# A change to a kernel

A Trainium2 kernel in raw Bass. Each change is traced through the code before it is run; then its result is given, and at the end why.

## The inputs

From the reference program:

~~~python
kernel_name = 'mk_seq_preln_d2_jaxref_r4_711fb6'
~~~

The reference program's inputs, by name, type and shape:

~~~text
L0_attn_x: float32 [4, 1024, 256]
L0_attn_W_attn: float32 [256, 768]
L0_attn_b_attn: float32 [768]
L0_attn_W_proj: float32 [256, 256]
L0_attn_b_proj: float32 [256]
L0_ffn_wqkv: float32 [2, 256, 1536]
L0_ffn_q_scale: float32 [2, 64]
L0_ffn_k_scale: float32 [2, 64]
L0_ffn_wo: float32 [2, 512, 256]
L0_ffn_ln_g: float32 [2, 256]
L0_ffn_ln_b: float32 [2, 256]
L0_ffn_w1: float32 [2, 256, 1364]
L0_ffn_b1: float32 [2, 1364]
L0_ffn_w2: float32 [2, 682, 256]
L0_ffn_b2: float32 [2, 256]
L1_attn_W_in: float32 [256, 1024]
L1_attn_conv_w: float32 [4, 512]
L1_attn_conv_b: float32 [512]
L1_attn_W_x: float32 [512, 48]
L1_attn_W_dt: float32 [16, 512]
L1_attn_b_dt: float32 [512]
L1_attn_A_log: float32 [512, 16]
L1_attn_D: float32 [512]
L1_attn_W_out: float32 [512, 256]
L1_ffn_w_router: float32 [256, 32]
L1_ffn_w_gate: float32 [32, 256, 256]
L1_ffn_w_up: float32 [32, 256, 256]
L1_ffn_w_down: float32 [32, 256, 256]
~~~

## The kernel

This version passes the check below. Parts that the changes do not touch are left out, as marked.

~~~python
from contextlib import ExitStack
import numpy as np
import concourse.bass as bass
from concourse import mybir
from concourse.alu_op_type import AluOpType as ALU
ACT = mybir.ActivationFunctionType
AX = mybir.AxisListType
F32 = mybir.dt.float32
BF16 = mybir.dt.bfloat16
I32 = mybir.dt.int32
U32 = mybir.dt.uint32
P = 128
SEQS, SEQ, DIM = 4, 1024, 256
# ... lines 14 to 20 left out
HEADS, HD = 16, 16
GROUPS = 4
GH = HEADS // GROUPS
GW = GH * HD
NEG = -1e30
class Count:
    def __init__(self, sem, n, unroll=2, ahead=2):
        self.sem, self.n, self.unroll, self.ahead = sem, n, unroll, ahead
    def prime(self, eng):
        eng.sem_inc(self.sem, self.n * self.ahead)
    def of(self, i, u, k):
        return i * (self.unroll * self.n) + ((self.ahead + u) * self.n + k)
    def ago(self, i, u, d):
        return self.of(i, u, (1 - d) * self.n)
class Transfers:
    def __init__(self, even, odd, n):
        self.sems, self.n = (even, odd), 16 * n
    def prime(self, eng):
        for sem in self.sems:
            eng.sem_inc(sem, self.n)
    def done(self, i, u, k=None):
        return self.sems[u], i * self.n + (self.n + (self.n if k is None else 16 * k))
    def before(self, i, u):
        return self.sems[u], i * self.n + self.n
class Pool_:
# ... lines 46 to 51 left out
    def sb(self, name, shape, dt=F32):
        return self.ctx.enter_context(self.nc.sbuf_tensor(f"{self.tag}_{name}", shape, dt))
    def ps(self, name, shape, dt=F32):
        return self.ctx.enter_context(self.nc.psum_tensor(f"{self.tag}_{name}", shape, dt))
    def sem(self, name):
        self.sems.append(self.nc.alloc_semaphore(f"{self.tag}_{name}"))
        return self.sems[-1]
    def transfers(self, name, n=1):
        return Transfers(self.sem(name + "_even"), self.sem(name + "_odd"), n)
    def count(self, name, n, unroll=2, ahead=2):
        return Count(self.sem(name), n, unroll, ahead)
# ... lines 63 to 81 left out
def start_of(eng, i, u, size, n=2):
    first = i * (n * size) + u * size
    return first if isinstance(i, int) else eng.snap(first)
# ... lines 85 to 91 left out
class Gate:
    def __init__(self, sp, passed):
        self.sp, self.passed = sp, passed
    def wait_ge(self, sem, value):
        self.sp.wait_ge(sem, value)
        self.sp.sem_inc(self.passed, 1)
# ... lines 98 to 127 left out
def phase_qkv(nc, T):
    with ExitStack() as ctx:
        a = Pool_(nc, ctx, "A")
        ident = a.sb("ident", [P, P])
# ... lines 132 to 145 left out
        x_loaded = a.transfers("x_loaded")
# ... lines 147 to 154 left out
        qk_stored = a.transfers("qk_stored", 12)
        v_stored = a.transfers("v_stored", GROUPS)
# ... lines 157 to 159 left out
        def _(sp):
# ... lines 161 to 163 left out
            sp.dma_start(ident[:, :], T["ident"][:, :]).then_inc(w_loaded, 16)
# ... lines 165 to 174 left out
            def store(i, u):
# ... lines 176 to 183 left out
                for g in range(GROUPS):
                    sp.dma_start(T["v"][bass.ds(seq * (GROUPS * SEQ) + g * SEQ + u * CHUNK, CHUNK), :]
# ... lines 186 to 188 left out
            for u in range(2):
                gate.wait_ge(*qk_stored.done(pairs - 1, u))
                gate.wait_ge(*v_stored.done(pairs - 1, u))
        @block.vector
        def _(dve):
# ... lines 194 to 198 left out
            def first(i, u):
                dve.wait_ge(*x_loaded.done(i, u))
                norm.statistics(nc, dve, x[:, u, :, :], u)
                norm.inverse(nc, dve, i, u)
                dve.wait_ge(turned.sem, turned.ago(i, u, 2))
                for t in range(CT):
                    last = norm.normalise(nc, xn[:, u, t, :], x[:, u, t, :], u, t)
                last.then_inc(xn_ready.sem, 1)
# ... lines 207 to 229 left out
        def _(act):
# ... lines 231 to 236 left out
            def first(i, u):
                norm.deviation(nc, act, i, u)
                act.wait_ge(turned.sem, turned.of(i, u, 1))
                act.wait_ge(product.sem, product.ago(i, u, 2))
                nc.scalar.copy(xT[:, u, :, :], pT[:, u, :, :]).then_inc(xT_ready.sem, 1)
            def second(i, u):
# ... lines 243 to 246 left out
                    nc.scalar.activation(qk[:, u, m, :], pO[:, m, :], ACT.Identity, bias=bias_qk[:, m:m + 1])
                    last = nc.scalar.activation(parts[:, u, 0, m, :], pO[:, m, :], ACT.Identity,
                                                bias=bias_qk[:, m:m + 1])
                    last.then_inc(qk_out.sem, 1)
                act.drain()
                act.sem_inc(part_ready.sem, 1)
            skewed(act, pairs, first, second)
        @block.tensor
        def _(pe):
            turned.prime(pe)
            product.prime(pe)
            pe.wait_ge(w_loaded, 64)
            def first(i, u):
                pe.wait_ge(xn_ready.sem, xn_ready.of(i, u, 1))
                pe.wait_ge(xT_ready.sem, xT_ready.ago(i, u, 2))
                for k in range(KD):
                    for t in range(CT):
                        last = nc.tensor.transpose(pT[:, u, k, t * P:(t + 1) * P], xn[:, u, t, k * P:(k + 1) * P],
                                                   ident[:, :])
                last.then_inc(turned.sem, 1)
            def second(i, u):
                pe.wait_ge(xT_ready.sem, xT_ready.of(i, u, 1))
                for m in range(4):
                    if m < 2:
                        pe.wait_ge(v_out.sem, v_out.of(i, u, m - 1))
                    else:
                        pe.wait_ge(qk_out.sem, qk_out.of(i, u, m - 3))
                    for k in range(KD):
                        last = nc.tensor.matmul(pO[:, m, :], w[:, k, m * P:(m + 1) * P], xT[:, u, k, :],
                                                start=k == 0, stop=k == KD - 1)
                    last.then_inc(product.sem, 1)
                for j in range(2):
                    pe.wait_ge(qk_out.sem, qk_out.of(i, u, j + 1))
                    for t in range(2):
                        for k in range(KD):
                            last = nc.tensor.matmul(pO[:, j, t * DIM:(t + 1) * DIM],
                                                    xT[:, u, k, (2 * j + t) * P:(2 * j + t + 1) * P],
                                                    w[:, k, 2 * DIM:3 * DIM], start=k == 0, stop=k == KD - 1)
                    last.then_inc(product.sem, 1)
            skewed(pe, pairs, first, second)
# ... lines 287 to 295 stand in the diff
    middle = 512 * (np.arange(8) // 4) + 256
    centre = (4 * middle[:, None] * slope.reshape(GROUPS, 1, GH)).reshape(GROUPS, 1, 32)
    key = np.arange(P)[:, None] + 128 * (np.arange(8) - 4)[None] - 256
    key_bias = (key[None, :, :, None] * slope.reshape(GROUPS, 1, 1, GH)).reshape(GROUPS * P, 32)
    future = np.where(np.arange(P)[None] > np.arange(P)[:, None], NEG, 0.0).astype(np.float32)
    spread = np.zeros((P, P), np.float32)
# ... lines 302 to 308 stand in the diff
    with ExitStack() as ctx:
        a = Pool_(nc, ctx, "B")
        QB = SEQ // P
        max_units = [(qb, kc, h) for qb in range(QB) for kc in range(1 + qb // 4) for h in range(GH)]
        exp_units = [(Q, kb, hp) for Q in range(2) for kb in range(4 * Q + 4) for hp in range(2)]
        NM, NE = len(max_units), len(exp_units)
        HALF = 8
        ident = a.sb("ident", [P, P])
        ident_b = a.sb("ident_b", [P, P], BF16)
        future = a.sb("future", [P, 2, P])
        future_b = a.sb("future_b", [P, 2, P], BF16)
# ... lines 320 to 327 stand in the diff
        key_bias = a.sb("key_bias", [P, 2, 8, GH])
        part_max = a.sb("part_max", [P, 2, 2, QB, GH])
        row_max = a.sb("row_max", [P, QB * GH])
        minus_max = a.sb("minus_max", [P, QB, GH])
        shift = a.sb("shift", [P, 2, QB, P], BF16)
        probs = a.sb("probs", [P, 3, 2, 512])
        y = a.sb("y", [P, 2, 512])
        inv = a.sb("inv", [P, 2, 512])
        yn = a.sb("yn", [P, 2, 512])
        p_max = a.ps("p_max", [P, 2, 512])
# ... lines 338 to 348 stand in the diff
        misc_full = a.count("misc_full", 4)
        misc_read = a.count("misc_read", 4)
        scored_T = a.count("scored_T", NE)
        exped = a.count("exped", NE)
        weighted = a.count("weighted", NE)
        y_out = a.count("y_out", 2)
        yn_ready = a.count("yn_ready", 2)
# ... lines 356 to 361 stand in the diff
        def _(sp):
            gate = Gate(sp, a.sem("passed"))
# ... lines 364 to 376 stand in the diff
                gate.wait_ge(weighted.sem, weighted.ago(i, u, 2))
                sem = loaded.sems[u]
                for n, (q_part, k_part) in enumerate(((0, 0), (0, 1), (1, 0), (1, 1), (0, 2), (2, 0))):
# ... lines 380 to 387 stand in the diff
                             ).then_inc(sem, 16)
                sp.dma_start(key_bias[:, u, :, :].rearrange("p a b -> p (a b)"), T["key_bias"][bass.ds(r128, P), :]
                             ).then_inc(sem, 16)
            def store(i, u):
                r64 = start_of(sp, i, u, GW)
                for Q in range(2):
                    gate.wait_ge(yn_ready.sem, yn_ready.of(i, u, Q + 1))
                    for h in range(GH):
                        sp.dma_start(T["yT"][bass.ds(r64 + HD * h, HD), 512 * Q:512 * Q + 512],
                                     yn[32 * h:32 * h + HD, Q, :]).then_inc(stored[Q].sem, 16)
            early(sp, pairs, load, store)
            for Q in range(2):
                sp.wait_ge(stored[Q].sem, stored[Q].of(pairs - 1, 1, 64))
# ... lines 401 to 408 stand in the diff
            pool.drain()
            gate = Gate(pool, a.sem("pool_passed"))
# ... lines 411 to 420 stand in the diff
        @block.vector
        def _(dve):
            maxed.prime(dve)
            shift_ready.prime(dve)
            misc_read.prime(dve)
            yn_ready.prime(dve)
            dve.wait_ge(fixed, FIXED)
            nc.vector.tensor_copy(ident_b[:, :], ident[:, :])
            nc.vector.memset(shift[:, :, :, :], 0.0)
            nc.vector.memset(part_max[:, :, 1, :, :], 4.0 * NEG)
            nc.vector.tensor_copy(future_b[:, :, :], future[:, :, :]).then_inc(cast, 1)
            dve.drain()
            def maxima(i, u, n):
                qb, kc, h = max_units[n]
                dve.wait_ge(scored.sem, scored.of(i, u, n + 1))
                keys = min(512, (qb + 1) * P - 512 * kc)
                nc.vector.reduce_max(part_max[:, u, kc, qb, h:h + 1], p_max[:, n % 2, 0:keys],
                                     AX.X).then_inc(maxed.sem, 1)
            def shifts(i, u):
                dve.drain()
                dve.wait_ge(*loaded.done(i, u))
                nc.vector.tensor_tensor(row_max[:, :], part_max[:, u, 0, :, :].rearrange("p a b -> p (a b)"),
                                        part_max[:, u, 1, :, :].rearrange("p a b -> p (a b)"), ALU.max)
                dve.drain()
                nc.vector.tensor_tensor(minus_max[:, :, :], centre[:, u, :].rearrange("p (a b) -> p a b", a=QB),
                                        row_max[:, :].rearrange("p (a b) -> p a b", a=QB), ALU.subtract)
                dve.drain()
                dve.wait_ge(misc_full.sem, misc_full.of(i, u, 2 - 8))
                nc.vector.tensor_copy(shift[:, u, :, 1::32], minus_max[:, :, :])
                dve.drain()
                nc.vector.tensor_tensor(shift[:, u, :, 2::32], minus_max[:, :, :], shift[:, u, :, 1::32],
                                        ALU.subtract).then_inc(shift_ready.sem, 1)
                for Q in range(2):
                    dve.wait_ge(misc_full.sem, misc_full.of(i, u, Q + 1))
                    for h in range(GH):
                        last = nc.vector.tensor_copy(q[96:P, u, h, 512 * Q:512 * Q + 512], p_misc[32 * h:32 * h + 32, :])
                    last.then_inc(misc_read.sem, 1)
            def divide(i, u, Q):
                dve.wait_ge(misc_full.sem, misc_full.of(i, u, 3 + Q))
                nc.vector.reciprocal(inv[:, Q, :], p_misc[:, :]).then_inc(misc_read.sem, 1)
                dve.drain()
                dve.wait_ge(stored[Q].sem, stored[Q].ago(i, u, 1))
                nc.vector.tensor_tensor(yn[:, Q, :], y[:, Q, :], inv[:, Q, :], ALU.mult).then_inc(yn_ready.sem, 1)
            def first(i, u):
                for n in range(NM):
                    maxima(i, u, n)
# ... lines 467 to 474 stand in the diff
                shifts(i, u)
            def second(i, u):
                divide(i, u, 0)
                divide(i, u, 1)
            woven(dve, pairs, first, both, second)
        @block.scalar
        def _(act):
            exped.prime(act)
            y_out.prime(act)
            def exps(i, u, n):
                Q, kb, hp = exp_units[n]
                skip = width(Q, kb)
                act.wait_ge(scored_T.sem, scored_T.of(i, u, n + 1))
                act.wait_ge(weighted.sem, weighted.of(i, u, n - 2))
                for e in range(2):
                    last = nc.scalar.activation(probs[:, n % 3, e, skip:512], p_exp[:, n % 2, e, skip:512], ACT.Exp,
                                                bias=key_bias[:, u, kb - 4 * Q + 4, 2 * hp + e:2 * hp + e + 1],
                                                scale=0.25)
                last.then_inc(exped.sem, 1)
            def take(i, u, Q):
                act.wait_ge(weighted.sem, weighted.of(i, u, (HALF, NE)[Q]))
                act.wait_ge(yn_ready.sem, yn_ready.of(i, u, Q - 1))
                nc.scalar.copy(y[:, Q, :], p_acc[:, :]).then_inc(y_out.sem, 1)
            def second(i, u):
                act.wait_ge(*loaded.done(i, u))
                for n in range(NE):
                    exps(i, u, n)
                    if n == HALF:
                        take(i, u, 0)
                take(i, u, 1)
            with act.Fori(0, pairs) as i:
                second(i, 0)
                second(i, 1)
        @block.tensor
        def _(pe):
            scored.prime(pe)
            misc_full.prime(pe)
            scored_T.prime(pe)
            weighted.prime(pe)
            pe.wait_ge(cast, 1)
            pe.wait_ge(fixed, FIXED)
            def score(i, u, n):
                qb, kc, h = max_units[n]
                keys = min(512, (qb + 1) * P - 512 * kc)
                own = kc == qb // 4
                pe.wait_ge(maxed.sem, maxed.of(i, u, n - 1))
                last = nc.tensor.matmul(p_max[:, n % 2, 0:keys], q[:, u, h, qb * P:(qb + 1) * P],
                                        k[:, u, h, 512 * kc:512 * kc + keys], start=True, stop=not own)
                if own:
                    last = nc.tensor.matmul(p_max[:, n % 2, keys - P:keys], ident_b[:, :], future_b[:, 0, :],
                                            start=False, stop=True)
                last.then_inc(scored.sem, 1)
            def turn(i, u):
                pe.wait_ge(shift_ready.sem, shift_ready.of(i, u, 1))
                for Q in range(2):
                    pe.wait_ge(misc_read.sem, misc_read.of(i, u, Q))
                    for t in range(4):
                        last = nc.tensor.matmul(p_misc[:, t * P:(t + 1) * P], shift[:, u, 4 * Q + t, :], ident_b[:, :],
                                                start=True, stop=True)
                    last.then_inc(misc_full.sem, 1)
            def score_T(i, u, n):
                Q, kb, hp = exp_units[n]
                skip = width(Q, kb)
                own = kb >= 4 * Q
                pe.wait_ge(exped.sem, exped.of(i, u, n - 1))
                if n == 0:
                    pe.wait_ge(misc_read.sem, misc_read.of(i, u, 2))
                for e in range(2):
                    h = 2 * hp + e
                    last = nc.tensor.matmul(p_exp[:, n % 2, e, skip:512], k[:, u, h, kb * P:(kb + 1) * P],
                                            q[:, u, h, 512 * Q + skip:512 * Q + 512], start=True, stop=not own)
                if own:
                    for e in range(2):
                        last = nc.tensor.matmul(p_exp[:, n % 2, e, skip:skip + P], ident_b[:, :], future_b[:, 1, :],
                                                start=False, stop=True)
                last.then_inc(scored_T.sem, 1)
            def weigh(i, u, n):
# ... lines 552 to 558 stand in the diff
                for e in range(2):
                    h = 2 * hp + e
                    last = nc.tensor.matmul(p_acc[32 * h:32 * h + 32, skip:512], v[:, u, kb, h, :],
                                            probs[:, n % 3, e, skip:512], start=kb == 0, stop=kb == 4 * Q + 3,
                                            tile_position=(0, 32 * h))
                last.then_inc(weighted.sem, 1)
            def spread_sum(i, u, Q):
                pe.wait_ge(y_out.sem, y_out.of(i, u, Q + 1))
                pe.wait_ge(misc_read.sem, misc_read.of(i, u, 2 + Q))
                nc.tensor.matmul(p_misc[:, :], spread[:, :], y[:, Q, :], start=True, stop=True
                                 ).then_inc(misc_full.sem, 1)
            def exp_part(i, u, n):
                score_T(i, u, n)
                if n:
                    weigh(i, u, n - 1)
                if n == HALF + 2:
                    spread_sum(i, u, 0)
# ... lines 576 to 596 stand in the diff
                for n in range(NE):
                    exp_part(i, u, n)
                last_part(i, u)
            woven(pe, pairs, first, both, second)
def phase_project(nc, T):
    with ExitStack() as ctx:
        a = Pool_(nc, ctx, "C")
        w = a.sb("w", [P, KD, DIM])
        bias = a.sb("bias", [P, CT, DIM])
        yT = a.sb("yT", [P, 2, KD, CHUNK])
        x = a.sb("x", [P, 2, CT, DIM])
        x1 = a.sb("x1", [P, 2, CT, DIM])
        z = a.sb("z", [P, 2, CT, DIM])
        out = a.ps("out", [P, 2, CT, DIM])
        norm = Norm(a)
        fixed = a.sem("fixed")
        loaded = a.transfers("loaded", 2)
        biased = a.count("biased", 1)
        product = a.count("product", 1)
        x1_ready = a.count("x1_ready", 1)
        z_ready = a.count("z_ready", 1)
        x1_stored = a.transfers("x1_stored")
        z_stored = a.transfers("z_stored")
        first_row = a.sem("first_row")
        pairs = CHUNKS // 2
        block = ctx.enter_context(nc.Block())
        @block.sync
        def _(sp):
            gate = Gate(sp, a.sem("passed"))
            for s in (loaded, x1_stored, z_stored):
                s.prime(sp)
            sp.dma_start(w[:, :, :], T["w_proj"].rearrange("(k p) n -> p k n", p=P)).then_inc(fixed, 16)
            for t in range(CT):
                sp.dma_start(bias[:, t, :], T["b_proj"].rearrange("(a n) -> a n", a=1).broadcast_to([P, DIM])
                             ).then_inc(fixed, 16)
            sp.dma_start(T["z"][0:1, :], T["zeros"][0:1, :]).then_inc(first_row, 16)
            def load(i, u):
                tok = start_of(sp, i, u, CHUNK)
                row = start_of(sp, i, 0, DIM, n=1)
# ... lines 636 to 650 left out
            for u in range(2):
                sp.wait_ge(*x1_stored.done(pairs - 1, u))
                sp.wait_ge(*z_stored.done(pairs - 1, u))
            sp.wait_ge(first_row, 16)
        @block.gpsimd
        def _(pool):
# ... lines 657 to 659 left out
            with pool.Fori(0, pairs) as i:
                for u in range(2):
                    gate.wait_ge(*loaded.done(i, u))
# ... lines 663 to 691 left out
        def _(pe):
            product.prime(pe)
            pe.wait_ge(fixed, 16 * 5)
            with pe.Fori(0, pairs) as i:
                for u in range(2):
                    pe.wait_ge(*loaded.done(i, u))
# ... lines 698 to 706 left out
def rope_tables():
    half = np.arange(0, LD, 2).astype(np.float32)
    inv_freq = (np.float32(1.0) / (10000.0 ** (half.astype(np.float64) / LD)).astype(np.float32)).astype(np.float32)
    t = np.arange(SEQ, dtype=np.float32)
    freqs = (t[:, None] * inv_freq[None]).astype(np.float64)
    base = ((half + np.float32(0.4 * LD)) / np.float32(1.4 * LD)).astype(np.float64)
    scale = base[None] ** ((t[:, None] - SEQ // 2) / (WIN // 2))
    cos, sin = np.cos(freqs), np.sin(freqs)
    rows = [cos * scale, cos * scale, -sin * scale, sin * scale, cos / scale, cos / scale, -sin / scale, sin / scale]
    table = np.concatenate(rows, 1).astype(np.float32)
    own = np.where(np.arange(P)[None] > np.arange(P)[:, None], NEG, 0.0)
    before = np.where(np.arange(P)[None] < np.arange(P)[:, None], NEG, 0.0)
    flags = np.zeros((TILES // 2, P, 2), np.float32)
# ... lines 720 to 722 left out
    return {"rope": np.concatenate([table] * SEQS), "band": np.stack([own, before]).astype(np.float32),
            "flags": flags.reshape(-1, 2)}
def phase_window(nc, T, layer):
    with ExitStack() as ctx:
        a = Pool_(nc, ctx, f"D{layer}")
        ident = a.sb("ident", [P, P])
# ... lines 729 to 769 left out
        fixed = a.sem("fixed")
        cast = a.sem("cast")
        loaded = a.transfers("loaded", 4)
        rest_loaded = a.transfers("rest_loaded")
# ... lines 774 to 785 left out
        v_ready = a.count("v_ready", 1)
# ... lines 787 to 798 left out
        stored = a.transfers("stored")
# ... lines 800 to 804 left out
        def _(sp):
# ... lines 806 to 808 left out
            sp.dma_start(T["z1"][0:1, :], T["zeros"][0:1, :]).then_inc(first_row, 16)
            sp.dma_start(ident[:, :], T["ident"][:, :]).then_inc(fixed, 16)
# ... lines 811 to 837 left out
            for u in range(2):
                sp.wait_ge(*stored.done(pairs - 1, u))
            sp.wait_ge(first_row, 16)
        place = [n ^ 3 if n % 4 in (1, 2) else n for n in range(LH)]
        def quarters(eng, front1, back1, front2, back2):
            front1(0, 0)
            front2(0, 0)
            with eng.Fori(0, pairs - 1) as i:
                for at, before in (((i, 1), (i, 0)), ((i + 1, 0), (i, 1))):
                    front1(*at)
                    back1(*before)
                    front2(*at)
# ... lines 850 to 860 left out
        def _(pool):
# ... lines 862 to 869 left out
            nc.gpsimd.tensor_copy(ident_b[:, :], ident[:, :])
# ... lines 871 to 874 left out
            def step(i, u):
                gate.wait_ge(*loaded.done(i, u))
# ... lines 877 to 905 left out
        def _(dve):
# ... lines 907 to 934 left out
            def back2(i, u):
# ... lines 936 to 945 left out
                dve.wait_ge(*rest_loaded.done(i, u))
# ... lines 947 to 952 left out
        def _(act):
            for s in (hT_ready, squared, qkT_ready, v_ready, exped, pT_ready_2, yT_ready):
# ... lines 955 to 967 left out
            def back1(i, u):
                act.wait_ge(qkv.sem, qkv.of(i, u, 3))
                act.wait_ge(weighted.sem, weighted.ago(i, u, 1))
                nc.scalar.copy(v[:, u, :], front[:, 3, :]).then_inc(v_ready.sem, 1)
# ... lines 972 to 982 left out
            def front2(i, u):
                for n, (dst, bank) in enumerate(((qT[:, u, :, :], 1), (kT[:, :, u, :], 2))):
                    act.wait_ge(qk_turned.sem, qk_turned.of(i, u, n + 1))
                    act.wait_ge(scored.sem, scored.ago(i, u, 1))
                    nc.scalar.copy(dst, front[:, bank, :].rearrange("p (a b) -> p a b", b=P)
# ... lines 988 to 997 left out
        def _(pe):
# ... lines 999 to 1002 left out
            def front1(i, u):
                pe.wait_ge(h_ready.sem, h_ready.of(i, u, 1))
                pe.wait_ge(hT_ready.sem, hT_ready.ago(i, u, 1))
                for k in range(KD):
                    last = nc.tensor.transpose(front[:, 0, k * P:(k + 1) * P], h[:, u, k * P:(k + 1) * P], ident[:, :])
                last.then_inc(h_turned.sem, 1)
                pe.wait_ge(hT_ready.sem, hT_ready.of(i, u, 1))
                for m in range(3):
                    if m < 2:
                        pe.wait_ge(qkT_ready.sem, qkT_ready.ago(i, u, 1))
                    else:
                        pe.wait_ge(v_ready.sem, v_ready.ago(i, u, 1))
# ... lines 1015 to 1018 left out
            def front2(i, u):
                for n, src in enumerate((qr, kr)):
                    pe.wait_ge(rotated.sem, rotated.of(i, u, n + 1))
                    pe.wait_ge(kn_ready.sem, kn_ready.of(i, u, 1))
                    for t in range(LH // 2):
                        last = nc.tensor.transpose(front[:, 1 + n, t * P:(t + 1) * P],
                                                   src[:, 2 * t:2 * t + 2, :].rearrange("p a b -> p (a b)"), ident[:, :])
# ... lines 1026 to 1041 left out
            def back2(i, u):
                for n in range(2):
                    pe.wait_ge(exped.sem, exped.of(i, u, n + 1))
                    for m in range(4 * n, 4 * n + 4):
                        for s in range(2):
                            last = nc.tensor.transpose(scores[:, m, s, :], probs[:, m, s, :], ident[:, :])
# ... lines 1048 to 1050 left out
                pe.wait_ge(v_ready.sem, v_ready.of(i, u, 1))
# ... lines 1052 to 1057 left out
                for k in range(INNER // P):
                    last = nc.tensor.transpose(p_yT[:, k * P:(k + 1) * P],
                                               y[:, 2 * k:2 * k + 2, :].rearrange("p a b -> p (a b)"), ident[:, :])
# ... lines 1061 to 1070 left out
def phase_feed_forward(nc, T, layer, last_layer):
    with ExitStack() as ctx:
        a = Pool_(nc, ctx, f"E{layer}")
        src, dst = T["z1"], T["x2"] if last_layer else T["z"]
        ident = a.sb("ident", [P, P])
# ... lines 1076 to 1094 left out
        fixed = a.sem("fixed")
        loaded = a.transfers("loaded", 2)
        rest_loaded = a.transfers("rest_loaded", 2 if last_layer else 1)
# ... lines 1098 to 1106 left out
        stored = a.transfers("stored")
# ... lines 1108 to 1112 left out
        def _(sp):
# ... lines 1114 to 1119 left out
            for out_, in_ in (
                (ident[:, :], T["ident"][:, :]),
# ... lines 1122 to 1135 left out
            def load(i, u):
# ... lines 1137 to 1139 left out
                sp.dma_start(h[:, u, :, 0:P], tiles(src[bass.ds(tok + 1, CHUNK), 0:P])).then_inc(loaded.sems[u], 16)
                sp.dma_start(h[:, u, :, P:DIM], tiles(src[bass.ds(tok, CHUNK), P:DIM])).then_inc(loaded.sems[u], 16)
                gate.wait_ge(z2_ready.sem, z2_ready.ago(i, u, 2))
                sp.dma_start(rest[:, u, :, :], tiles(src[bass.ds(tok + 1, CHUNK), :])).then_inc(rest_loaded.sems[u], 16)
# ... lines 1144 to 1146 left out
            def store(i, u):
                tok = start_of(sp, i, u, CHUNK)
                gate.wait_ge(z2_ready.sem, z2_ready.of(i, u, 1))
                sp.dma_start(dst[bass.ds(tok + off, CHUNK), :].rearrange("(t p) d -> p t d", p=P), z2[:, u, :, :]
                             ).then_inc(stored.sems[u], 16)
            early(sp, pairs, load, store)
            for u in range(2):
                sp.wait_ge(*stored.done(pairs - 1, u))
        @block.gpsimd
        def _(pool):
# ... lines 1157 to 1159 left out
            with pool.Fori(0, pairs) as i:
                for u in range(2):
                    gate.wait_ge(*rest_loaded.done(i, u))
# ... lines 1163 to 1167 left out
                    pool.sem_inc(rest_ready.sem, 1)
        @block.vector
        def _(dve):
# ... lines 1171 to 1174 left out
            def first(i, u):
                dve.wait_ge(*loaded.done(i, u))
                if u == 0:
                    nc.vector.tensor_scalar(h[:, u, 0, P:DIM], h[:, u, 0, P:DIM], keep[:, 0:1], None, ALU.mult)
                    dve.drain()
                norm.statistics(nc, dve, h[:, u, :, :], u)
                norm.inverse(nc, dve, i, u)
                dve.wait_ge(turned.sem, turned.ago(i, u, 2))
                for t in range(CT):
                    last = norm.normalise(nc, hn[:, u, t, :], h[:, u, t, :], u, t)
                last.then_inc(hn_ready.sem, 1)
# ... lines 1186 to 1205 left out
            def first(i, u):
                norm.deviation(nc, act, i, u)
                act.wait_ge(product.sem, product.ago(i, u, 2))
                act.wait_ge(turned.sem, turned.of(i, u, 1))
                for k in range(KD):
                    last = nc.scalar.activation(hT[:, u, k, :], p_T[:, k, :], ACT.Identity, bias=shift[:, k:k + 1],
                                                scale=gain[:, k:k + 1])
                last.then_inc(hT_ready.sem, 1)
# ... lines 1214 to 1222 left out
        def _(pe):
# ... lines 1224 to 1226 left out
            def first(i, u):
                pe.wait_ge(hn_ready.sem, hn_ready.of(i, u, 1))
                pe.wait_ge(hT_ready.sem, hT_ready.ago(i, u, 1))
                for k in range(KD):
                    for t in range(CT):
                        last = nc.tensor.transpose(p_T[:, k, t * P:(t + 1) * P], hn[:, u, t, k * P:(k + 1) * P],
                                                   ident[:, :])
                last.then_inc(turned.sem, 1)
# ... lines 1235 to 1257 left out
def phase_in_projection(nc, T):
    with ExitStack() as ctx:
        a = Pool_(nc, ctx, "F")
        M = 2 * XT
        ident = a.sb("ident", [P, P])
# ... lines 1263 to 1270 left out
        fixed = a.sem("fixed")
        loaded = a.transfers("loaded")
# ... lines 1273 to 1278 left out
        stored = a.transfers("stored", M)
# ... lines 1280 to 1282 left out
        def _(sp):
# ... lines 1284 to 1286 left out
            sp.dma_start(ident[:, :], T["ident"][:, :]).then_inc(fixed, 16)
# ... lines 1288 to 1301 left out
            for u in range(2):
                sp.wait_ge(*stored.done(pairs - 1, u))
        @block.vector
        def _(dve):
# ... lines 1306 to 1308 left out
            def first(i, u):
                dve.wait_ge(*loaded.done(i, u))
                norm.statistics(nc, dve, x[:, u, :, :], u)
                norm.inverse(nc, dve, i, u)
                dve.wait_ge(turned.sem, turned.ago(i, u, 2))
                for t in range(CT):
                    last = norm.normalise(nc, xn[:, u, t, :], x[:, u, t, :], u, t)
                last.then_inc(xn_ready.sem, 1)
# ... lines 1317 to 1327 left out
            def first(i, u):
                norm.deviation(nc, act, i, u)
                act.wait_ge(turned.sem, turned.of(i, u, 1))
                act.wait_ge(product.sem, product.ago(i, u, 2))
                nc.scalar.copy(xT[:, u, :, :], p_T[:, u, :, :]).then_inc(xT_ready.sem, 1)
# ... lines 1333 to 1340 left out
        def _(pe):
# ... lines 1342 to 1344 left out
            def first(i, u):
                pe.wait_ge(xn_ready.sem, xn_ready.of(i, u, 1))
                pe.wait_ge(xT_ready.sem, xT_ready.ago(i, u, 2))
                for k in range(KD):
                    for t in range(CT):
                        last = nc.tensor.transpose(p_T[:, u, k, t * P:(t + 1) * P], xn[:, u, t, k * P:(k + 1) * P],
                                                   ident[:, :])
                last.then_inc(turned.sem, 1)
# ... lines 1353 to 1364 left out
def phase_dt(nc, T):
    with ExitStack() as ctx:
# ... lines 1367 to 1387 left out
        fixed = a.sem("fixed")
        U = 1
        loaded = a.count("loaded", 16, U, 1)
# ... lines 1391 to 1476 left out
        def _(act):
# ... lines 1478 to 1482 left out
            with act.Fori(0, SEQS) as i:
# ... lines 1484 to 1490 left out
                for m in range(XT):
                    act.wait_ge(dt_done.sem, dt_done.of(i, 0, m + 1))
                    act.wait_ge(ndt_ready.sem, ndt_ready.of(i, 0, m - 1))
                    src = p_dt[:, m % 2, :, :].rearrange("p a b -> p (a b)")
                    nc.scalar.activation(lin[:, m % 2, :], src, ACT.Identity, bias=dt_b[:, m:m + 1], scale=-1.0)
# ... lines 1496 to 1522 left out
def phase_scan(nc, T):
    with ExitStack() as ctx:
# ... lines 1525 to 1527 left out
        ident = a.sb("ident", [P, P])
# ... lines 1529 to 1542 left out
        fixed = a.sem("fixed")
        rate_ready = a.sem("rate_ready")
        loaded = a.count("loaded", 16 * 2, 1, 1)
# ... lines 1546 to 1557 left out
        def _(sp):
# ... lines 1559 to 1561 left out
            sp.dma_start(ident[:, :], T["ident"][:, :]).then_inc(fixed, 16)
# ... lines 1563 to 1644 left out
        def _(pe):
            summed.prime(pe)
            pe.wait_ge(fixed, 16 * NFIX)
            with pe.Fori(0, SEQS) as i:
                for n, (s, m) in enumerate(units):
# ... lines 1650 to 1652 left out
                    for c in range(2):
                        last = nc.tensor.matmul(p_y[:, m, c, :], ident[:, :],
# ... lines 1655 to 1658 left out
CAPACITY = int(-(-1.25 * TOKENS // EXPERTS))
SLOTS = EXPERTS * CAPACITY
def phase_router(nc, T):
    with ExitStack() as ctx:
        a = Pool_(nc, ctx, "I")
        ident = a.sb("ident", [P, P])
# ... lines 1665 to 1667 left out
        zeros = a.sb("zeros", [P, SLOTS // P // 4 * DIM])
# ... lines 1669 to 1686 left out
        fixed = a.sem("fixed")
        zeros_ready = a.sem("zeros_ready")
        zeroed = a.sem("zeroed")
        loaded = a.transfers("loaded", 2)
# ... lines 1691 to 1700 left out
        stored = a.transfers("stored", 4)
# ... lines 1702 to 1704 left out
        def _(sp):
# ... lines 1706 to 1708 left out
            sp.dma_start(ident[:, :], T["ident"][:, :]).then_inc(fixed, 16)
# ... lines 1710 to 1733 left out
            for u in range(2):
                sp.wait_ge(*stored.done(pairs - 1, u))
        @block.gpsimd
        def _(pool):
            gate = Gate(pool, a.sem("pool_passed"))
            base_ready.prime(pool)
            nc.gpsimd.memset(zeros[:, :], 0.0).then_inc(zeros_ready, 1)
# ... lines 1741 to 1747 left out
        def _(dve):
# ... lines 1749 to 1752 left out
            def first(i, u):
                dve.wait_ge(product.sem, product.of(i, u, 1))
                dve.wait_ge(*loaded.done(i, u))
                dve.wait_ge(base_ready.sem, base_ready.ago(i, u, 2))
                nc.vector.tensor_tensor(x3[:, u, :, :], p_out[:, u, :, :], x[:, u, :, :], ALU.add
                                        ).then_inc(x3_ready.sem, 1)
                dve.drain()
                norm.statistics(nc, dve, x3[:, u, :, :], u)
                norm.inverse(nc, dve, i, u)
                dve.wait_ge(*stored.before(i, u))
                for t in range(CT):
                    last = norm.normalise(nc, xt[:, u, t, :], x3[:, u, t, :], u, t)
                last.then_inc(xt_ready.sem, 1)
# ... lines 1766 to 1786 left out
        def _(act):
# ... lines 1788 to 1792 left out
            for n in range(4):
                act.dma_start(T["slots_x"][n * rows:(n + 1) * rows, :].rearrange("(p t) d -> p (t d)", p=P),
                              zeros[:, :]).then_inc(zeroed, 16)
            def first(i, u):
                norm.deviation(nc, act, i, u)
# ... lines 1798 to 1810 left out
        def _(pe):
# ... lines 1812 to 1814 left out
            def first(i, u):
                pe.wait_ge(*loaded.done(i, u))
                pe.wait_ge(x3_ready.sem, x3_ready.ago(i, u, 2))
                for t in range(CT):
                    for k in range(XT):
                        last = nc.tensor.matmul(p_out[:, u, t, :], ygT[:, u, k, t * P:(t + 1) * P], w[:, k, :],
                                                start=k == 0, stop=k == XT - 1)
                last.then_inc(product.sem, 1)
            def second(i, u):
                pe.wait_ge(xt_ready.sem, xt_ready.of(i, u, 1))
                pe.wait_ge(xT_ready.sem, xT_ready.ago(i, u, 1))
                for k in range(KD):
                    for t in range(CT):
                        last = nc.tensor.transpose(p_T[:, k, t * P:(t + 1) * P], xt[:, u, t, k * P:(k + 1) * P],
                                                   ident[:, :])
# ... lines 1830 to 1839 left out
def slot_tables():
    upto = (np.arange(P)[:, None] <= np.arange(P)[None]).astype(np.float32)
    token = (np.arange(TILES)[None] * P + np.arange(P)[:, None] + SLOTS).astype(np.float32)
    numbers = np.tile(np.arange(EXPERTS, dtype=np.float32) - EXPERTS, (P, 1))
# ... lines 1844 to 1864 left out
        loaded = a.sem("loaded")
# ... lines 1866 to 1926 left out
def phase_scatter(nc, T):
    with ExitStack() as ctx:
# ... lines 1929 to 1931 left out
        loaded = a.transfers("loaded", 2)
# ... lines 1933 to 1952 left out
        def _(pool):
            gate = Gate(pool, a.sem("pool_passed"))
            with pool.Fori(0, pairs) as i:
                for u in range(2):
                    gate.wait_ge(*loaded.done(i, u))
# ... lines 1958 to 1961 left out
def phase_experts(nc, T):
    with ExitStack() as ctx:
        a = Pool_(nc, ctx, "L")
        REST = CAPACITY - P
        ident = a.sb("ident", [P, P])
# ... lines 1967 to 1978 left out
        fixed = a.sem("fixed")
        x_loaded = a.transfers("x_loaded", 2)
        w_loaded = a.transfers("w_loaded", 3)
# ... lines 1982 to 1988 left out
        stored = a.transfers("stored", 2)
# ... lines 1990 to 1992 left out
        def _(sp):
# ... lines 1994 to 1996 left out
            sp.dma_start(ident[:, :], T["ident"][:, :]).then_inc(fixed, 16)
            def load(i, u):
# ... lines 1999 to 2004 left out
                for dst, src in ((wg, "w_gate"), (wu, "w_up"), (wd, "w_down")):
                    sp.dma_start(dst[:, u, :, :], T[src][bass.ds(e, DIM), :].rearrange("(k p) n -> p k n", p=P)
# ... lines 2007 to 2014 left out
            for u in range(2):
                sp.wait_ge(*stored.done(pairs - 1, u))
# ... lines 2017 to 2020 left out
            def first(i, u):
                dve.wait_ge(silu.sem, silu.of(i, u, 1))
                dve.wait_ge(down.sem, down.ago(i, u, 2))
                nc.vector.tensor_tensor(hidden[:, u, :, :].rearrange("p k n -> p (k n)"),
                                        sg[:, u, :, :].rearrange("p k n -> p (k n)"),
                                        p_u[:, u, 0:KD * CAPACITY], ALU.mult).then_inc(hidden_ready.sem, 1)
# ... lines 2027 to 2047 left out
        def _(pe):
# ... lines 2049 to 2051 left out
            def first(i, u):
                pe.wait_ge(*x_loaded.done(i, u))
                pe.wait_ge(xT_ready.sem, xT_ready.ago(i, u, 2))
                for k in range(KD):
                    cols = slice(k * P, (k + 1) * P)
                    at = k * CAPACITY
                    nc.tensor.transpose(p_T[:, u, at:at + P], x[:, u, 0, cols], ident[:, :])
                    last = nc.tensor.transpose(p_T[:, u, at + P:at + CAPACITY], x[0:REST, u, 1, cols],
                                               ident[0:REST, 0:REST])
                last.then_inc(turned.sem, 1)
                pe.wait_ge(xT_ready.sem, xT_ready.of(i, u, 1))
                pe.wait_ge(*w_loaded.done(i, u))
                pe.wait_ge(hidden_ready.sem, hidden_ready.ago(i, u, 2))
                for w, p in ((wg, p_g), (wu, p_u)):
                    for m in range(KD):
                        for k in range(KD):
                            last = nc.tensor.matmul(p[:, u, m * CAPACITY:(m + 1) * CAPACITY],
                                                    w[:, u, k, m * P:(m + 1) * P], xT[:, u, k, :],
                                                    start=k == 0, stop=k == KD - 1)
                last.then_inc(gate_up.sem, 1)
# ... lines 2072 to 2080 left out
def phase_combine(nc, T):
    with ExitStack() as ctx:
# ... lines 2083 to 2089 left out
        loaded = a.transfers("loaded", 3)
        fetched = [a.sem(f"fetched_{u}") for u in range(2)]
        out_ready = a.count("out_ready", 1)
        stored = a.transfers("stored")
# ... lines 2094 to 2096 left out
        def _(sp):
# ... lines 2098 to 2112 left out
            for u in range(2):
                sp.wait_ge(*stored.done(pairs - 1, u))
        @block.gpsimd
        def _(pool):
            gate = Gate(pool, a.sem("pool_passed"))
            with pool.Fori(0, pairs) as i:
                for u in range(2):
                    gate.wait_ge(*loaded.done(i, u))
# ... lines 2121 to 2142 left out
_BETWEEN = {
    "v": (SEQS * GROUPS * SEQ, GW), "yT": (SEQS * DIM, SEQ),
# ... lines 2145 to 2150 left out
def tables():
    return {"ident": np.eye(P, dtype=np.float32), "zeros": np.zeros((1, DIM), np.float32),
# ... lines 2153 to 2169 left out
def kernel(**inputs):
# ... lines 2171 to 2173 left out
    arrays, T = {}, {}
    given = {name: np.ascontiguousarray(inputs[full]) for name, full in _INPUTS.items()}
    given = {name: a.reshape(_FLAT.get(name, a.shape)) for name, a in given.items()}
    for name, a in {**given, **tables()}.items():
        arrays[f"in_{name}"] = a
        T[name] = nc.dram_tensor(f"in_{name}", a.shape, mybir.dt.from_np(a.dtype), kind="ExternalInput").ap()
    for name, shape in _BETWEEN.items():
        T[name] = nc.dram_tensor(f"between_{name}", shape, F32, kind="Internal").ap()
    for name in ("q_parts", "k_parts"):
        T[name] = nc.dram_tensor(f"between_{name}", (3 * SEQS * DIM, SEQ), BF16, kind="Internal").ap()
    for name in ("slot_to", "slot_from"):
        T[name] = nc.dram_tensor(f"between_{name}", (P, TILES), I32, kind="Internal").ap()
# ... lines 2186 to 2188 left out
    return result.results[0]["out_x"].reshape(SEQS, SEQ, DIM)
~~~

## The check

Each version is built for the chip and then run in the instruction-level simulator with its race detector on. The run must end, and the outputs must be finite and agree with the reference within bounds. A version can fail by a data race, a semaphore race, a deadlock, NaN or inf, wrong values, a read of memory that it has not written, or a refusal by the build. The simulator fills memory that was never written with NaN and refuses most reads of bytes that still belong to an earlier tile. The race detector takes semaphore waits and drains, with what follows from them, as order. Queue order serves between TensorE's matmuls and transposes, except in the row-tile case below; on another engine it does not order a compute instruction's write after an earlier compute instruction's read, whatever the distance. It also counts as data races, when nothing orders them, two engines on one PSUM bank and 32-partition quadrant, reads included; two matmuls from different row tiles of one tiling mode into one bank and quadrant; and two Pool instructions in which different Q7 cores both read or both write the same 16 partitions, the cores being counted from each operand's start partition. A wait on an engine's compute instruction covers its earlier compute instructions. Most reads of SBUF or PSUM bytes last written under another tensor's name are refused, padding included.

## Change 1, to the kernel above

~~~diff
--- before.py
+++ after.py
@@ -287,9 +287,10 @@
 def attention_tables():
     slope = 0.5 ** np.arange(1, HEADS + 1)
     j = np.arange(SEQ)
-    q_rows = np.zeros((32, GH, SEQ), np.float32)
+    bf16 = mybir.dt.np(BF16)
+    q_rows = np.zeros((4, GH, SEQ), bf16)
     q_rows[0] = q_rows[3] = 1.0
-    k_rows = np.zeros((GROUPS, 32, GH, SEQ), np.float32)
+    k_rows = np.zeros((GROUPS, 4, GH, SEQ), np.float32)
     k_rows[:, 1:3] = 1.0
     k_rows[:, 0] = (4 * slope[:, None] * (j - j % 8)).reshape(GROUPS, GH, SEQ)
     k_rows[:, 3] = (4 * slope[:, None] * (j % 8)).reshape(GROUPS, GH, SEQ)
@@ -302,7 +303,7 @@
     for h in range(GH):
         spread[32 * h + 16, 32 * h:32 * h + 32] = 1.0
     seqs = lambda t: np.ascontiguousarray(np.concatenate([t] * SEQS), np.float32)
-    return {"q_rows": q_rows, "k_rows": seqs(k_rows.reshape(GROUPS * 32, GH, SEQ)),
+    return {"q_rows": q_rows, "k_rows": seqs(k_rows.reshape(GROUPS * 4, GH, SEQ)).astype(bf16),
             "centre": seqs(centre.reshape(GROUPS, 32)),
             "key_bias": seqs(key_bias), "future": np.stack([future, future.T.copy()]), "spread": spread}
 def phase_attention(nc, T):
@@ -320,8 +321,6 @@
         spread = a.sb("spread", [P, P])
         q = a.sb("q", [P, 2, GH, SEQ], BF16)
         k = a.sb("k", [P, 2, GH, SEQ], BF16)
-        bias_rows = a.sb("bias_rows", [P, GH, SEQ])
-        first_rows = a.sb("first_rows", [P, GH, SEQ])
         v_raw = a.sb("v_raw", [P, 2, QB, GW])
         v = a.sb("v", [P, 2, QB, GH, 32])
         centre = a.sb("centre", [P, 2, QB * GH])
@@ -338,11 +337,11 @@
         p_exp = a.ps("p_exp", [P, 2, 2, 512])
         p_acc = a.ps("p_acc", [P, 512])
         p_misc = a.ps("p_misc", [P, 512])
-        fixed, FIXED = a.sem("fixed"), 16 * 4
+        fixed, FIXED = a.sem("fixed"), 16 * 3
         cast = a.sem("cast")
-        loaded = a.transfers("loaded", 16)
-        bias_read = a.count("bias_read", 1)
-        v_ready = a.count("v_ready", 2)
+        cleared = a.sem("cleared")
+        loaded = a.transfers("loaded", 17)
+        v_ready = a.count("v_ready", 1)
         scored = a.count("scored", NM)
         maxed = a.count("maxed", NM)
         shift_ready = a.count("shift_ready", 1)
@@ -356,6 +355,10 @@
         stored = [Count(a.sem(f"stored_{n}"), 64, 2, 1) for n in range(2)]
         pairs = SEQS * GROUPS // 2
         block = ctx.enter_context(nc.Block())
+        LAG = 5
+        def beside(n):
+            at = lambda n: max(0, n - LAG) * NM // (NE - LAG)
+            return range(at(n), at(n + 1))
         def width(Q, kb):
             return max(0, kb - 4 * Q) * P
         @block.sync
@@ -364,13 +367,13 @@
             loaded.prime(sp)
             stored[0].prime(sp)
             stored[1].prime(sp)
-            for dst, src in ((ident[:, :], T["ident"][:, :]), (first_rows[96:P, :, :], T["q_rows"]),
-                             (future[:, :, :], T["future"].rearrange("a p n -> p a n")),
+            for dst, src in ((ident[:, :], T["ident"][:, :]), (future[:, :, :], T["future"].rearrange("a p n -> p a n")),
                              (spread[:, :], T["spread"][:, :])):
                 sp.dma_start(dst, src).then_inc(fixed, 16)
+            sp.wait_ge(cleared, 1)
             def load(i, u):
                 r64 = start_of(sp, i, u, GW)
-                r32 = start_of(sp, i, u, 32)
+                r4 = start_of(sp, i, u, 4)
                 r1 = start_of(sp, i, u, 1)
                 r128 = start_of(sp, i, u, P)
                 r1024 = start_of(sp, i, u, SEQ)
@@ -380,8 +383,8 @@
                     for x, name, part in ((q, "q_parts", q_part), (k, "k_parts", k_part)):
                         sp.dma_start(x[HD * n:HD * n + HD, u, :, :], T[name][bass.ds(r64 + part * SEQS * DIM, GW), :]
                                      .rearrange("(h d) t -> d h t", h=GH)).then_inc(sem, 16)
-                gate.wait_ge(bias_read.sem, bias_read.ago(i, u, 1))
-                sp.dma_start(bias_rows[96:P, :, :], T["k_rows"][bass.ds(r32, 32), :, :]).then_inc(sem, 16)
+                sp.dma_start(k[96:100, u, :, :], T["k_rows"][bass.ds(r4, 4), :, :]).then_inc(sem, 16)
+                sp.dma_start(q[96:100, u, :, :], T["q_rows"]).then_inc(sem, 16)
                 sp.dma_start(v_raw[:, u, :, :], T["v"][bass.ds(r1024, SEQ), :].rearrange("(t p) d -> p t d", p=P)
                              ).then_inc(sem, 16)
                 sp.dma_start(centre[:, u, :], T["centre"][bass.ds(r1, 1), :].broadcast_to([P, QB * GH])
@@ -401,8 +404,10 @@
         @block.gpsimd
         def _(pool):
             v_ready.prime(pool)
-            bias_read.prime(pool)
-            pool.wait_ge(fixed, FIXED)
+            for x in (q, k):
+                nc.gpsimd.memset(x[96:P, :, :, :], 0.0)
+                pool.drain()
+            pool.sem_inc(cleared, 1)
             nc.gpsimd.memset(v[:, :, :, :, HD:32], 0.0)
             pool.drain()
             nc.gpsimd.memset(v[:, :, :, :, HD:HD + 1], 1.0)
@@ -411,10 +416,6 @@
             with pool.Fori(0, pairs) as i:
                 for u in range(2):
                     gate.wait_ge(*loaded.done(i, u))
-                    pool.drain()
-                    nc.gpsimd.tensor_copy(k[96:P, u, :, :], bias_rows[96:P, :, :]).then_inc(bias_read.sem, 1)
-                    nc.gpsimd.tensor_copy(q[96:P, u, :, :], first_rows[96:P, :, :]).then_inc(v_ready.sem, 1)
-                    pool.drain()
                     nc.gpsimd.tensor_copy(v[:, u, :, :, 0:HD],
                                           v_raw[:, u, :, :].rearrange("p t (h d) -> p t h d", h=GH)
                                           ).then_inc(v_ready.sem, 1)
@@ -467,8 +468,8 @@
                 shifts(i, u)
             def both(i, u, j, w):
                 for n in range(NE):
-                    maxima(i, u, 2 * n)
-                    maxima(i, u, 2 * n + 1)
+                    for m in beside(n):
+                        maxima(i, u, m)
                     if n == HALF + 3:
                         divide(j, w, 0)
                 divide(j, w, 1)
@@ -552,7 +553,7 @@
                 Q, kb, hp = exp_units[n]
                 skip = width(Q, kb)
                 if n == 0:
-                    pe.wait_ge(v_ready.sem, v_ready.of(i, u, 2))
+                    pe.wait_ge(v_ready.sem, v_ready.of(i, u, 1))
                 if n == 0 or n == HALF:
                     pe.wait_ge(y_out.sem, y_out.of(i, u, n // HALF))
                 pe.wait_ge(exped.sem, exped.of(i, u, n + 1))
@@ -576,21 +577,18 @@
             def last_part(i, u):
                 weigh(i, u, NE - 1)
                 spread_sum(i, u, 1)
-            def rows_ready(i, u):
+            def first(i, u):
                 pe.wait_ge(*loaded.done(i, u))
-                pe.wait_ge(bias_read.sem, bias_read.of(i, u, 1))
-                pe.wait_ge(v_ready.sem, v_ready.of(i, u, 1))
-            def first(i, u):
-                rows_ready(i, u)
                 for n in range(NM):
                     score(i, u, n)
                 turn(i, u)
             def both(i, u, j, w):
-                rows_ready(i, u)
                 for n in range(NE):
                     exp_part(j, w, n)
-                    score(i, u, 2 * n)
-                    score(i, u, 2 * n + 1)
+                    if n == LAG:
+                        pe.wait_ge(*loaded.done(i, u))
+                    for m in beside(n):
+                        score(i, u, m)
                 last_part(j, w)
                 turn(i, u)
             def second(i, u):
~~~

### Trace

1. Hunks in order.
 - `attention_tables`: `q_rows` becomes (4, GH, SEQ) bf16, `k_rows` (GROUPS, 4, GH, SEQ); the returned `k_rows` is cast to bf16.
 - Buffers: `bias_rows` and `first_rows` go.
 - Semaphores: FIXED 64 to 48, new `cleared`, `loaded` 16 to 17 transfers, `bias_read` gone, `v_ready` 2 to 1.
 - New `LAG = 5` and `beside(n)`.
 - SP: three fixed DMAs, a wait on `cleared`, `r32` to `r4`; DMAs write `k[96:100]` and `q[96:100]` directly.
 - Pool: memsets of `q[96:P]` and `k[96:P]`, `sem_inc(cleared)`; the fixed wait, two copies and two loop drains go.
 - DVE: `both` runs `maxima` by `beside(n)`.
 - PE: `v_ready.of(i, u, 1)`; `rows_ready` goes; in `both` the `loaded` wait moves to n == LAG, and scores follow `beside(n)`.

2. Tables. `q_rows[0] = q_rows[3] = 1.0` and `k_rows[:, 0..3]` fit four rows. Does bf16 lose bits? Row 0 is a power-of-two slope times j - j%8 = 8m, m at most 127, so seven bits; row 3 is a slope times at most 7. Both are exact, and the old path also ended in bf16 tiles. `k_rows` has SEQS*GROUPS*4 = 64 rows. `start_of(sp, i, u, 4)` gives 8i + 4u: 0, 4, ..., and for i=7, u=1, 60. The slice 60:64 is in bounds. The source dtype equals the destination dtype, so this is no cast, which the Trainium skill's DMA page would restrict to GpSimd. The `tables()` lines that carry the arrays on are left out.

3. Transfer count. Six parts times two is 12, plus `k_rows`, `q_rows`, `v_raw`, `centre` and `key_bias`: 17. Each semaphore is primed with 272 and `done(i, u)` asks i*272 + 544. For i=0 that is 272 + 17*16 = 544; for i=7, 2448 = 9*272. Fixed DMAs are `ident`, `future`, `spread`: 48, matching DVE and PE. Pool no longer reads anything that `fixed` covers.

4. Who writes rows 96 to 127 before PE reads them? Pool memsets both halves of `q` and `k`, drains after each, then raises `cleared`. SP passes `sp.wait_ge(cleared, 1)` before any load DMA. PE reads after `loaded.done(i, u)`, whose DMAs come after that wait, so the memset of rows 100 to 127 is ordered before the read by the chain, as is the DMA write of rows 96 to 99. All bytes are written under the names `q` and `k`. The start order cannot loop: Pool needs nothing before `cleared`.

5. Are rows 100 to 127 still right later? DVE copies all 32 rows from `p_misc` into `q[96:P]`. `shift` is zero except in columns 1 and 2 modulo 32, so `p_misc` rows 32h+1 and 32h+2 carry the shift and the others zero. Rows 100 to 127 of `q` stay zero, and those of `k` are never rewritten. At the next use of slot u the `q_rows` DMA restores 1, 0, 0, 1 in rows 96 to 99. The max pass therefore sees rows 0 and 3, and the exponential pass rows 1 and 2, as before.

6. Can the new DMA write of `q[96:100, u]` overtake the last users? The load waits for `weighted.ago(i, u, 2)` = 48i + (1+u)*24, with 48 primed. At (0,0) it is 24 and at (0,1) 48, both met by the prime. At (1,0) it is 72, the end of unit (0,0). Before that unit's first `score_T`, PE waits for `misc_read.of(i, u, 2)`, so both groups of DVE copies are done. The max-pass reads precede on PE, and a TensorE wait covers earlier matmuls. The removed `bias_read` wait guarded only `bias_rows`, which is gone.

7. Pool rule on cores. The memset of `q[96:P]` counts cores 0 and 1 on partitions 96 to 127; the memset of `v[:, ...]` counts cores 6 and 7 there. Does a drain lie between? The loop body ends in `pool.drain()` after the `k` memset, so yes. `q` and `k` memsets use the same cores. In the Fori only the 128-partition `v` copy is left, so both removed drains, which separated copies with different core maps, have nothing left to separate. The `v` memsets are drained before the loop.

8. `v_ready`, n=1, primed 2: `of(i, u, 1)` = 2i + u + 3. Unit (0,0) asks 3, reached by the first copy; (7,1) asks 18 = 2 + 16. Could a Pool write of `v[:, u]` hit weigh reads of two units back, or an old write? Pool waits for `loaded.done`, SP waited for `weighted` of that unit, and that weigh waited for the older `v_ready`. The same chain protects `v_raw` from the next load. The memset columns are covered, since a wait on a Pool compute instruction covers earlier compute ones.

9. `beside`. NM = (4 + 8)*4 = 48; NE = 8 + 16 = 24; NE - LAG = 19. at(0..5) = 0, at(6) = 2, at(12) = 336//19 = 17, at(13) = 20, at(24) = 48. Trips 0 to 4 are empty, n=5 gives 0 and 1, n=12 gives 17, 18, 19, and n=23 ends with 47. Each unit is covered once in order; DVE and PE use the same function. `score` m waits for `maxed.of(i, u, m - 1)`: maxima m-2 done, the previous tenant of bank m % 2. Three in a row still alternate, so PE and DVE never meet in a bank. At m=0 the value refers to maxima 46 of the previous unit, also bank 0.

10. Does the moved PE wait uncover a read? Trips 0 to 4 touch only slot w of unit (j, w), whose `loaded` PE waited for before scoring it; `weigh` has its own `v_ready` wait. At n=5 the wait stands before `score(i, u, 0)`.

11. Deadlock at the divide? DVE reaches `divide(j, w, 0)` after maxima 0 to 16 at n=11. It needs `misc_full` 3, raised in `exp_part(10)`, before scores of trips 10 and 11. That spread sum needs `y_out` 1 from ACT's take after exps(8), needing weighted 8, issued in `exp_part(8)`. PE's scores up to trip 9 need only maxima that DVE runs freely. Later scores wait while DVE divides, which needs only the old store. `last_part` then needs `misc_read` 3, given by that divide. `early` and `woven` are left out, but the SP gates that `early` calls lose only `bias_read`.

12. Semaphore races. A later round of `loaded` increments starts only after `weighted` of the slot's unit, which follows PE's wait, Pool's through `v_ready`, DVE's through `shift_ready` and ACT's through `exped`. `cleared` has one increment and one wait. Names: one semaphore gone and one added; 32 KiB per partition freed.

13. Weighing: no fault was found. The riskiest new access is the direct DMA into `q[96:100, u]`, over rows that Pool clears and DVE rewrites; `sp.wait_ge(cleared, 1)` and `gate.wait_ge(weighted.sem, weighted.ago(i, u, 2))` close it. What remains is in unseen lines, chiefly how bf16 tables travel as inputs. The forecast is that the version passes.

Verdict before the run: it passes the check (chance of passing: 90 in 100).

### Result

The version passed the check.

## Why change 1 passed

A near version failed with a data race:

~~~text
RaceCondition: Single-core race (core 0)
WRITE(B_q) without proper synchronization with prior op WRITE(B_q) which is Pool instruction #33, but this WRITE is only synchronized with Pool instructions through #32. The current op is SDMA packets on HWDGE queue of SP (qSPDynamicHW) engines 0,1,2,3 (#156 on engine 0).
Prior Instruction I-1167 :  PL Memset out=[dt.bfloat16@B_q_set+786432:[[8192, 32], [1, 8192]]] mode=Const constant=0 
[cut]
~~~

From that version to this one:

~~~diff
--- before.py
+++ after.py
@@ -371,4 +371,5 @@
                              (spread[:, :], T["spread"][:, :])):
                 sp.dma_start(dst, src).then_inc(fixed, 16)
+            sp.wait_ge(cleared, 1)
             def load(i, u):
                 r64 = start_of(sp, i, u, GW)
~~~

The place that could most easily have broken is the start of slot rows 96 to 99. Pool zeroes `q[96:P]` and `k[96:P]`, while SP now writes `q[96:100, u, :, :]` and `k[96:100, u, :, :]` by DMA. The code orders them: each memset is followed by `pool.drain()`, then comes `pool.sem_inc(cleared, 1)`, and SP passes `sp.wait_ge(cleared, 1)` before any load.

The near version lacks only that wait. Its message names the pair's older side, the bf16 Pool Memset of `B_q`, 32 partitions by 8192 elements, and a later DMA on the SP queue over engines 0 to 3. Four engines fit the 4-partition `q_rows` DMA. It is also the only DMA into `q` that meets partitions 96 to 127, since the part loads end at row 95. Unordered, a late memset could zero the ones in rows 96 and 99.

The deciding rule is that queues of different engines are unordered without a semaphore. The Trainium skill's architecture overview states it, and the message applies it. Before the change Pool alone filled these rows ahead of the DVE copies, from staging tiles.

Later rounds are held by `gate.wait_ge(weighted.sem, weighted.ago(i, u, 2))`. The other reordering, by `beside`, visits all 48 units once in order on both engines.

The trace in hindsight. Step 4 decided the case: it asked who writes rows 96 to 127 first and closed on `sp.wait_ge(cleared, 1)`, the very line missing from the near version. Recounted and right: 17 transfers, 272 and 2448; `weighted` 24, 48 and 72; `v_ready` 3 and 18; at(12) = 17, at(13) = 20, at(24) = 48. Step 6's "guarded only `bias_rows`" fits the SP gate; PE's removed wait on `bias_read` covered Pool's copy into `k`, now covered by `loaded`. The pass settles the doubts on `tables()` (step 2) and on `early` and `woven` (step 11), all left out, for the simulator. A chip run is not run.

To carry over. When DMAs start to write directly into rows that another engine clears once at setup, check that the issuing queue waits on a semaphore raised by the clear itself or after the clear has drained, and that each later rewrite waits for the last reader and the last writer of the slot.
